# A change to a kernel

A Trainium2 kernel in raw Bass. Each change is traced through the code before it is run; then its result is given, and at the end why.

## The inputs

From the reference program:

~~~python
kernel_name = 'mk_adaln_d2_jaxref_r8_0b6299'
~~~

The reference program's inputs, by name, type and shape:

~~~text
L0_attn_x: float32 [2, 1024, 256]
L0_attn_Wq: float32 [256, 256]
L0_attn_bq: float32 [256]
L0_attn_Wk: float32 [256, 256]
L0_attn_bk: float32 [256]
L0_attn_Wv: float32 [256, 256]
L0_attn_bv: float32 [256]
L0_attn_Wo: float32 [256, 256]
L0_attn_bo: float32 [256]
L0_ffn_Wg: float32 [256, 8]
L0_ffn_w1: float32 [8, 256, 896]
L0_ffn_w3: float32 [8, 256, 896]
L0_ffn_w2: float32 [8, 896, 256]
L0_c: float32 [2, 256]
L0_wmod: float32 [256, 1536]
L1_attn_Wq: float32 [256, 256]
L1_attn_Wk: float32 [256, 256]
L1_attn_Wv: float32 [256, 256]
L1_attn_Wo: float32 [256, 256]
L1_attn_gamma: float32 [16]
L1_attn_beta: float32 [16]
L1_ffn_gate_w: float32 [4, 16, 256]
L1_ffn_expert_w: float32 [4, 16, 256, 256]
L1_c: float32 [2, 256]
L1_wmod: float32 [256, 1536]
~~~

## The kernel

This version passes the check below. Parts that the changes do not touch are left out, as marked.

~~~python
from contextlib import ExitStack
import concourse.bass as bass
from concourse import mybir
F32 = mybir.dt.float32
F32R = mybir.dt.float32r
BF16 = mybir.dt.bfloat16
U32 = mybir.dt.uint32
I32 = mybir.dt.int32
ALU = mybir.AluOpType
ACT = mybir.ActivationFunctionType
AX_X = mybir.AxisListType.X
P = 128
D = 256
KC = D // P
B = 2
S = 1024
TB = S // P
T = B * TB
HN = 16
HD = D // HN
# ... lines 21 to 34 left out
GDEEP = 8
# ... lines 36 to 39 left out
LN_EPS = 1e-5
# ... lines 41 to 45 left out
        self.sem, self.n, self.at = sem, 0, {}
    def plan(self, label, k=1):
        self.n += k
        self.at[label] = self.n
    def wait(self, eng, label):
        eng.wait_ge(self.sem, self.at[label])
def adaln_kernel(nc, x, cT0, wmod0, wqkv0, bqkv0, wo0, bo0, wg, w1, w3, w2,
                 cT1, wmod1, wqkv1, wo1, gamma, beta, gw1, ew1, consts, out):
    ctx = ExitStack()
    with ctx:
# ... lines 56 to 65 left out
        X = sb("X", [P, T, D], F32)
# ... lines 67 to 72 left out
        MOD = sb("MOD", [P, B, 3 * D], F32)
        STAT = sb("STAT", [P, T, 6], F32)
        MV = sb("MV", [P, T, 2], F32)
        SM = sb("SM", [P, 6, T], F32)
        GT2 = sb("GT2", [P, 2, D], F32)
# ... lines 78 to 82 left out
        Q = sb("Q", [P, HN // 2, S], F32R, sa)
        K = [sb("KA", [P, HN // 2, S], F32R, sa), sb("KB", [P, HN // 2, S], F32R, sa)]
        V = sb("V", [P, TB, HN, HD + 1], F32, sa)
# ... lines 86 to 94 left out
        OT = sb("OT", [P, S], F32, sa)
        ON = sb("ON", [P, TB, D], F32, sa)
# ... lines 97 to 102 left out
        MR = sb("MR", [P, 2, 2 * TB * HN], F32, sa)
# ... lines 104 to 112 left out
        sb("BELOW", [P, 3 * (HN // 2) * S + TB * HN * (HD + 1) + 2 * 4 * S], F32, sh)
        HATS = sb("HATS", [P, 4, D], F32, sh)
        sh.close()
        BELOW_W = 3 * (HN // 2) * S + TB * HN * (HD + 1) + 2 * 4 * S + 2 * 2 * KC * P
        sh = ExitStack()
        sb("BELOW2", [P, 3 * (HN // 2) * S + TB * HN * (HD + 1)], F32, sh)
# ... lines 119 to 125 left out
        SUMS = ON[0:32, 0:4, :].rearrange("p a d -> p (a d)")
        SQR = ON[:, :, :].rearrange("p (g a) d -> p g (a d)", g=4)
# ... lines 128 to 131 left out
        MR1 = sb("MR1", [P, 2, 2 * TB * HN], F32, sh)
        sh.close()
        MSQ, RK = [[m[:, n, :].rearrange("p (t w h) -> p t w h", t=TB, w=2) for m in (MR, MR1)] for n in range(2)]
        def v_kept(t):
            return VR[:, t // 4, t // 2 % 2, t % 2 * D:t % 2 * D + D].rearrange("p (h c) -> p h c", h=HN)
        zero_rows = OT[:, 0:2 * D]
        no_slots = MR[:, :, :].rearrange("p a b -> p (a b)")
        TABLE = ON[:, :, :].rearrange("p (a t) d -> p a (t d)", a=2)
        VALL = V[:, :, :, :].rearrange("p t h c -> p (t h c)")
        ANGLES = [VALL[:, n * S:n * S + S] for n in range(2)]
        TURN = MOD[:, 0, 0:P]
# ... lines 143 to 146 left out
        W01 = sb("W01", [P, 2, T], F32, sf)
# ... lines 148 to 189 left out
        R13 = sb("R13", [P, 2, KC, HID], F32, sf)
        RW2 = sb("RW2", [P, HC, D], F32, sf)
        WB = sb("WB", [P, 2, WB_N], F32R, sf)
        HF = sb("HF", [P, T, D], F32, sf)
        GG = sb("GG", [P, HID], F32, sf)
        HH = sb("HH", [P, HC, SLOT], F32R, sf)
        HL = sb("HL", [P, HC, SLOT], F32R, sf)
# ... lines 197 to 203 stand in the diff
            hi, lo, w = (n * 2 * HID, WB_L13 + n * 2 * HID, 2 * HID) if n < 2 else (WB_H2, WB_L2, WB2)
            return WB[:, par, hi:hi + w], WB[:, par, lo:lo + w]
        sg = ExitStack()
        WM1 = sb("WM1", [P, KC, 3 * D], F32, sg)
        HR1 = sb("HR1", [P, 2, D], F32, sg)
        XH = sb("XH", [P, KC, T * P], F32R, sg)
        XL = sb("XL", [P, KC, T * P], F32R, sg)
# ... lines 211 to 218 left out
        EX = sb("EX", [P, T, E1], F32, sg)
# ... lines 220 to 228 left out
        USES = [("A", 0, 0), ("A", 0, 1), ("F", 0), ("A", 1, 0), ("A", 1, 1), ("F", 1)]
# ... lines 230 to 240 left out
        stats_ready = tally("stats_ready")
# ... lines 242 to 245 left out
        mod_ready = tally("mod_ready")
# ... lines 247 to 250 left out
        sq_in = tally("sq_in")
# ... lines 252 to 306 left out
        x_new = tally("x_new")
# ... lines 308 to 338 left out
        gathered = [sem(f"gathered{n}") for n in range(GDEEP)]
        g_first = sem("g_first")
        g_used = sem("g_used")
        q_zero = sem("q_zero")
# ... lines 343 to 363 left out
        for n in range(4):
            mod_w.plan(n, 16)
            mod_mm.plan(n, B)
            mod_ready.plan((n, "rows"), 2 * B if n % 2 else 2)
            for b in range(B):
                mod_ready.plan((n, b))
        for L in range(2):
            w_load.plan(L, 16 * (4 if L else 5))
# ... lines 372 to 380 stand in the diff
                    x_hat.plan((u, t))
                    scaled.plan((u, t))
                tr_done.plan((u, t))
                ht_hi.plan((u, t))
                if u != ("F", 0):
                    ht_lo.plan((u, t))
        for L, b in UNITS:
# ... lines 388 to 451 left out
        def transposes_in_flight(use):
# ... lines 453 to 455 left out
        def tile_transposed(use, t):
            return PS[:, t % transposes_in_flight(use), 0:D]
# ... lines 458 to 494 left out
        for L in range(2):
# ... lines 496 to 498 left out
            for st in STEPS[L]:
# ... lines 500 to 577 left out
                elif st[0] == "add":
                    x_new.plan(("A", L, 0, st[1]))
                    plan.pool += 0.7
            b = B - 1
            for t in range(TB):
# ... lines 583 to 588 left out
                x_new.plan(("A", L, b, t))
            if L == 0:
                for t in range(T):
                    x_new.plan(("F", 0, t))
# ... lines 593 to 625 left out
        def scale_tile(eng, use, t, h, done):
            b = ((0 if use[0] == "F" else use[2] * TB) + t) // TB
            done(eng.tensor_tensor(h, h, MOD[:, b, D:2 * D], ALU.mult))
        def shift_tile(pool, use, t, h):
            b = ((0 if use[0] == "F" else use[2] * TB) + t) // TB
            pool.tensor_tensor(h, h, MOD[:, b, 0:D], ALU.add).then_inc(h_ready.sem, 1)
# ... lines 632 to 643 left out
        def stacked_rows(L, b, g):
# ... lines 645 to 647 left out
            def load(eng, part):
                what, h, r = part
                if what == "none":
                    row = STK * h + MH
                    return eng.dma_start(Q[row:row + 2, 2 * g:2 * g + 2, :].bitcast(F32), slot_mem[0:4 * S // D, :].rearrange(
# ... lines 653 to 656 left out
                dst = (Q if what == "q" else K[h])[STK * h + HD * r:STK * h + HD * r + HD, 2 * g:2 * g + 2, :].bitcast(F32)
# ... lines 658 to 666 left out
        def _(sp):
# ... lines 668 to 670 left out
            def attention_loads(L):
# ... lines 672 to 675 left out
                if L == 0:
# ... lines 677 to 680 left out
                    sp.dma_start(X[:, :, :], x.rearrange("(t p) d -> p t d", p=P)).then_inc(x_load, 16)
# ... lines 682 to 684 left out
            attention_loads(0)
            def staged_out(L, b, c):
                for what in "qk":
                    for h in range(2):
                        cols = slice(512 * h, 512 * h + 512)
                        stg_lo.wait(sp, (L, b, c, what, h))
                        sp.dma_start(qk_mem[b, c, "qk".index(what), :, :, cols],
                                     STGR[:, "qk".index(what), :, cols].bitcast(F32)).then_inc(stg_out[what, h].sem, 16)
            def staged_batches(L):
                staged_out(L, 0, 0)
                staged_out(L, 0, 1)
                for g in range(NQ):
                    for load in stacked_rows(L, 0, g):
                        load(sp)
                    if g < 2:
                        staged_out(L, 1, g)
            sp.wait_ge(zero_t, 1)
            zrows = slot_mem.rearrange("(c p r) d -> c p (r d)", p=P, r=2)
            sp.dma_start(zrows[0], no_slots).then_inc(zero_first, 16)
            sp.wait_ge(rows_init, 6)
            staged_batches(0)
            for st in STEPS[0]:
# ... lines 707 to 713 left out
                for j in range(4):
                    row = STK * (j % 2) + MH
                    sp.dma_start(Q[row:row + 2, 2 * (g % NQ) + j // 2, :].bitcast(F32),
# ... lines 717 to 741 left out
                    slot_rows(s + 2)
                row = slot_at(s)
                sp.wait_ge(y_evac, s + 1)
                sp.dma_start(slot_mem[bass.ds(row, SLOT), :], YO[:, s % 2, :]).then_inc(y_out[s % 2], 16)
            sp.wait_ge(dn_mm, SLOTS + 2)
            sp.wait_ge(up_ready, E0)
            sp.wait_ge(dn_ready, E0)
            for par in range(2):
                sp.wait_ge(y_out[par], 16 * ((SLOTS + 1 - par) // 2))
            attention_loads(1)
            sp.wait_ge(q_zero, 2)
            staged_batches(1)
            st_done.wait(sp, (1, 0) + LAST_ST)
            sp.dma_start(WM1[:, :, :], wmod1[:, 3 * D:].rearrange("(k p) n -> p k n", p=P)).then_inc(mod_w.sem, 16)
            for l in range(L1N):
                sp.dma_start(GR[:, l, :, :], gw1[l].rearrange("(k p) e -> p k e", p=P)).then_inc(gw_load, 16)
            pv_done.wait(sp, (1, 0) + LAST_PV)
            ew_pairs = ew1.rearrange("(n e k p) m -> n k p e m", e=2, k=KC, p=P)
            for par in range(2):
                for k in range(KC):
                    sp.dma_start(ER[:, par, k, :, :], ew_pairs[par, k]).then_inc(er_load[par], 16)
# ... lines 763 to 775 left out
        def _(pool):
            link = Links(pool, pool_chain)
            def ffn_shifts(n, tile_of, tiles=range(T)):
                use = ("F", n)
                mod_ready.wait(pool, (2 * n + 1, "rows"))
                for t in tiles:
                    scaled.wait(pool, (use, t))
                    shift_tile(pool, use, t, tile_of(t))
            def rotate_columns(b):
                def low(n):
                    c, what, h = UNIT_PARTS[n]
                    cols = slice(512 * h, 512 * h + 512)
# ... lines 788 to 791 left out
                for n, (c, what, h) in enumerate(UNIT_PARTS):
                    cols = slice(512 * h, 512 * h + 512)
# ... lines 794 to 800 left out
            def mask(L, b):
                loads = {g + 1: stacked_rows(L, 1, g) for g in range(NQ)}
                for st in STEPS[L]:
# ... lines 804 to 812 left out
                    if st[0] == "add":
                        gated.wait(pool, (L, 0, st[1]))
                        pool.tensor_tensor(X[:, st[1], :], X[:, st[1], :], GT2[:, st[1] % 2, :], ALU.add).then_inc(x_new.sem, 1)
# ... lines 816 to 830 left out
                for t in range(TB):
                    gated.wait(pool, (L, b, t))
                    tile = X[:, b * TB + t, :]
                    pool.tensor_tensor(tile, tile, GT2[:, t % 2, :], ALU.add).then_inc(x_new.sem, 1)
# ... lines 835 to 882 left out
            for par in range(2):
                pool.wait_ge(y_out[par], 16 * ((SLOTS + 1 - par) // 2))
            for t in range(T):
                if t >= GDEEP:
                    pool.wait_ge(g_used, t - GDEEP + 1)
                for c in range(2):
                    pool.indirect_dma_start(G0[:, t % GDEEP, c, :], None, slot_mem[:, :],
                                            bass.IndirectOffsetOnAxis(ap=IX[:, c, t:t + 1], axis=0)
                                            ).then_inc(gathered[t % GDEEP], 16)
            pool.wait_ge(g_used, T)
            for c in range(2):
                pool.memset(Q[:, 4 * c:4 * c + 4, :].bitcast(F32), 0.0).then_inc(q_zero, 1)
            mask(1, 0)
            x_new.wait(pool, ("A", 1, 1, TB - 1))
            pool.wait_ge(gw_hi, 1)
            pool.tensor_tensor(GWL[:, :, :, :], GR[:, :, :, :], GWH[:, :, :, :].bitcast(F32), ALU.subtract).then_inc(gw_lo, 1)
            def low_pair(n, par):
                pool.wait_ge(er_hi, n + 1)
                pool.wait_ge(ex_mm, n * T + T)
                pool.tensor_tensor(EL[:, par, :, :, :], ER[:, par, :, :, :],
                                   EH[:, par, :, :, :].bitcast(F32), ALU.subtract).then_inc(er_lo, 1)
            ffn_shifts(1, lambda t: HR1[:, t % 2, :], range(0, 6))
# ... lines 905 to 911 left out
        def _(act):
            act.wait_ge(loaded, 48)
            act.activation(CS[:, :, :, :], CS[:, :, :, :], ACT.Silu).then_inc(silu_c, 1)
            def high_weights(L):
# ... lines 916 to 918 left out
                act.activation(WH[:, :, :], wraw, ACT.Copy).then_inc(w_hi.sem, 1)
                act.activation(WOH[:, :, :], woraw, ACT.Copy).then_inc(w_hi.sem, 1)
                if L == 0:
                    act.activation(BZ[0:2, :], braw[0:2, :], ACT.Copy).then_inc(w_hi.sem, 1)
                    act.activation(BOZ[0:2, :], boraw[0:2, :], ACT.Copy).then_inc(w_hi.sem, 1)
            def root(use):
                sq_in.wait(act, use)
                act.activation(SM[:, 1, :], SM[:, 0, :], ACT.Sqrt).then_inc(sq_out.sem, 1)
            def hat(use, t, h):
                if t >= 2 and use == ("F", 1):
                    tr_done.wait(act, (use, t - 2))
                act.activation(h, X[:, t, :], ACT.Identity, bias=SM[:, 4, t:t + 1],
                               scale=SM[:, 2, t:t + 1]).then_inc(x_hat.sem, 1)
            def transposed_hi(use, t):
                tr_done.wait(act, (use, t))
                if use == ("F", 0):
                    if t >= 2:
                        act.wait_ge(lg_mm, t - 1)
                    dst = HG[:, t % 2, :, :]
                else:
                    dst = XH[:, :, t * P:(t + 1) * P]
                act.activation(dst, tile_transposed(use, t).rearrange("p (k c) -> p k c", k=KC),
# ... lines 941 to 948 stand in the diff
                    x_tile = b * TB + t
                    act.activation(HAT[t % 4], X[:, x_tile, :], ACT.Identity, bias=SM[:, 4, x_tile:x_tile + 1],
                                   scale=SM[:, 2, x_tile:x_tile + 1]).then_inc(xn_ready.sem, 1)
                if b == 0:
                    w_ready.wait(act, L)
                    mod_mm.wait(act, 2 * L)
                for h in range(2):
                    for k in range(KC):
                        cols = slice(512 * h, 512 * h + 512)
                        ht_raw.wait(act, (L, b, h, k))
                        act.activation(HTT[0][:, k, cols], HTW[:, k, cols], ACT.Copy).then_inc(htt_hi.sem, 1)
            def rotate_columns(b):
                normalised_columns(0, b)
                def high(n):
                    c, what, h = UNIT_PARTS[n]
                    cols = slice(512 * h, 512 * h + 512)
                    y_ready.wait(act, (0, b, c, what, h))
                    act.activation(STG[what][0][:, cols], STG[what][1][:, cols].bitcast(F32), ACT.Copy).then_inc(stg_hi.sem, 1)
                for n, (c, what, h) in enumerate(UNIT_PARTS):
# ... lines 968 to 974 left out
                    if b == 0 and n < NQ:
                        rows_side_of(2, slice(2 * n, 2 * n + 2))
# ... lines 977 to 983 left out
                for t in range(TB):
                    v_mm.wait(act, (0, b, t))
                    act.activation(v_kept(t) if b else V[:, t, :, 0:HD], tile_v(t).rearrange("p (h c) -> p h c", h=HN),
                                   ACT.Copy).then_inc(v_ready.sem, 1)
            def project_columns(L, b):
                normalised_columns(L, b)
                for n, (c, what, h) in enumerate(UNIT_PARTS):
                    u = (L, b, c, what, h)
                    qk_mm.wait(act, u)
                    if c or b:
                        stg_out[what, h].wait(act, (L, b, 0) if c else (L, b - 1, 1))
                    src = PS[:, n % 4, :]
                    act.activation(STG[what][0][:, 512 * h:512 * h + 512], src, ACT.Identity,
                                   bias=BC[:, 0:1]).then_inc(stg_hi.sem, 1)
# ... lines 998 to 1003 stand in the diff
                    pr_done.wait(act, (L, b, t - 2))
                elif b:
                    pr_done.wait(act, (L, 0, TB - 2 + t))
                act.activation(HTH[:, t % 2, :, :], PS[:, bank[(L, b, "ont", t)], 0:D].rearrange("p (k c) -> p k c", k=KC),
                               ACT.Copy).then_inc(ont_hi.sem, 1)
            def attend(L, b):
                for st in STEPS[L]:
# ... lines 1011 to 1013 left out
                    if st[0] == "st" and not on_vector(L, st):
# ... lines 1015 to 1021 left out
                        act.activation(PR[:, k % 2, j, k * P:S], src, ACT.Exp if L == 0 else ACT.Square,
                                       scale=1.0 if L else 0.25).then_inc(p_act.sem, 1)
                    if st[0] == "pv" and st[2] == 4 * st[3] + 3:
# ... lines 1025 to 1028 left out
                        act.activation(OT[:, 512 * c:512 * c + 512], PS[:, 4 + c, :], ACT.Copy).then_inc(o_evac.sem, 1)
                for t in range(TB):
                    output_high(L, B - 1, t)
            def rows_side_of(n, pairs):
                act.activation((Q, K[0], K[1])[n][:, pairs, :], no_slots[:, None, 0:1].to_broadcast([P, pairs.stop - pairs.start, S]),
# ... lines 1034 to 1036 left out
            rows_side_of(0, slice(0, HN // 2))
            act.wait_ge(cvt, 5)
            high_weights(0)
            rows_side_of(1, slice(0, HN // 2))
            act.wait_ge(angle_tr, 2)
            for n in range(2):
                act.activation(TABLE[:, n, :], PS[:, (0, 6)[n]:(2, 8)[n], :].rearrange("p a c -> p (a c)"), ACT.Copy).then_inc(table, 1)
# ... lines 1044 to 1046 left out
            root(("F", 0))
            stats_ready.wait(act, ("F", 0))
            for t in range(T + 4):
                if t < T:
                    hat(("F", 0), t, HF[:, t, :])
                if t >= 4:
                    transposed_hi(("F", 0), t - 4)
            for n in range(3):
                act.wait_ge(wr_load[n], 16)
                act.activation(split_weights(n, 0)[0], raw_weights(n), ACT.Copy).then_inc(ws_hi, 1)
            act.wait_ge(gate_in, 1)
            act.activation(WT[:, 0, :], WT[:, 1, :], ACT.Exp).then_inc(gate_exp, 1)
            def slot_rows_high(s):
                act.wait_ge(xs_tr, s + 1)
                act.activation(XTH[:, :, :], PS[:, 7, 0:D].rearrange("p (k c) -> p k c", k=KC), ACT.Copy).then_inc(xs_hi, 1)
# ... lines 1062 to 1067 left out
            def hidden_high(s, h):
# ... lines 1069 to 1072 left out
                act.activation(HH[:, c0 // P:(c0 + w) // P, :], PS[:, 4 + h, 0:w].rearrange("p (c n) -> p c n", n=P),
                               ACT.Copy).then_inc(hd_hi, 1)
            for n in range(3):
                act.wait_ge(wr_load[n], 32)
                act.activation(split_weights(n, 1)[0], raw_weights(n), ACT.Copy).then_inc(ws_hi, 1)
            slot_rows_high(0)
            for s in range(SLOTS):
                hidden_silu(s, 0)
                hidden_silu(s, 1)
                if s + 1 < SLOTS:
                    slot_rows_high(s + 1)
# ... lines 1084 to 1098 stand in the diff
            act.wait_ge(gw_load, 16 * L1N)
            act.activation(GWH[:, :, :, :], GR[:, :, :, :], ACT.Copy).then_inc(gw_hi, 1)
            def high_pair(n, par, count):
                act.wait_ge(er_load[par], count)
                act.wait_ge(ex_mm, n * T + T)
                act.activation(EH[:, par, :, :, :], ER[:, par, :, :, :], ACT.Copy).then_inc(er_hi, 1)
            def gate_evac(l, c):
                gt_mm.wait(act, (l, c))
                if l:
                    gt_tr.wait(act, (l - 1, c))
                act.activation(LT[:, c * 512:(c + 1) * 512], PS[0:E1, 6, :], ACT.Copy).then_inc(gt_evac.sem, 1)
            def gate_exp_(l, c):
                gt_max.wait(act, (l, c))
                tiles = EX[:, 4 * c:4 * c + 4, :]
                act.activation(tiles, tiles, ACT.Exp).then_inc(gt_exp.sem, 1)
            def layer_input_hi(l, t):
                ln_tr.wait(act, (l, t))
                act.activation(XH[:, :, t * P:(t + 1) * P], PS[:, t % 2, 0:D].rearrange("p (k c) -> p k c", k=KC),
                               ACT.Copy).then_inc(ln_hi.sem, 1)
            root(("F", 1))
            high_pair(0, 0, 32)
            stats_ready.wait(act, ("F", 1))
            run_between(None, {"hat": lambda t: hat(("F", 1), t, HR1[:, t % 2, :]),
                               "hi": lambda t: transposed_hi(("F", 1), t),
# ... lines 1123 to 1133 left out
        def _(dve):
# ... lines 1135 to 1149 left out
            def spread(L):
                dve.tensor_copy(CB[:, :, :, :].rearrange("p k b c -> p (k b) c"),
                                CS[:, L, :, :].rearrange("p k b -> p (k b)")[:, :, None].to_broadcast([P, KC * B, P])
# ... lines 1153 to 1155 left out
            def modulation_rows(n):
                mod_mm.wait(dve, n)
                if n % 2 == 0:
                    src = PS[:, 3, 256:264].rearrange("p (w k b) -> p w k b", w=2, k=KC)
                    dve.tensor_copy(MODT[:, 0, :, :], src[:, 0, :, :]).then_inc(mod_ready.sem, 1)
                    dve.tensor_scalar(MODT[:, 1, :, :], src[:, 1, :, :], 1.0, None, ALU.add).then_inc(mod_ready.sem, 1)
                for b in range(B if n % 2 else 0):
                    src = modulation_of(b)
                    dve.tensor_copy(MOD[:, b, 0:D], src[:, 0:D]).then_inc(mod_ready.sem, 1)
                    dve.tensor_scalar(MOD[:, b, D:2 * D], src[:, D:2 * D], 1.0, None, ALU.add).then_inc(mod_ready.sem, 1)
                mod_ready.wait(dve, (n, "rows"))
# ... lines 1167 to 1177 stand in the diff
                w_load.wait(dve, 1)
                heads = {k: wraw[:, k, 0:2 * D].rearrange("p (h c) -> p h c", c=HD) for k in range(KC)}
                for k in range(KC):
                    link(dve.tensor_tensor(heads[k], heads[k], GB[:, 0, None, :].to_broadcast([P, 2 * HN, HD]), ALU.mult))
                    link(dve.tensor_reduce(FS[:, k, :], heads[k], AX_X, ALU.add))
                    dve.scalar_tensor_tensor(out=heads[k], in0=FS[:, k, :, None].to_broadcast([P, 2 * HN, HD]), scalar=-1.0 / HD,
                                             in1=heads[k], op0=ALU.mult, op1=ALU.add).then_inc(w_folded, 1)
                link(dve.memset(BLK[:, :], 0.0))
                dve.tensor_reduce(BLK[:, 24:32], ident.rearrange("p (h c) -> p h c", c=HD), AX_X, ALU.add)
                link(dve.tensor_reduce(BC[:, 1:2], GB[:, 1, :], AX_X, ALU.add))
                link(dve.tensor_scalar(BC[:, 1:2], BC[:, 1:2], -1.0 / HD, None, ALU.mult))
                link(dve.tensor_scalar(GB[:, 1, :], GB[:, 1, :], BC[:, 1:2], None, ALU.add))
                link(dve.tensor_reduce(FS[:, 2, 0:HD], ident.rearrange("p (h c) -> p c h", c=HD), AX_X, ALU.add))
                link(dve.tensor_tensor(FS[:, 3, 0:HD], FS[:, 2, 0:HD], GB[:, 1, :], ALU.mult))
                dve.tensor_reduce(BC[:, 0:1], FS[:, 3, 0:HD], AX_X, ALU.add).then_inc(w_folded, 1)
# ... lines 1193 to 1196 left out
                for dst, raw in ((BZ, braw), (BOZ, boraw)) if L == 0 else ():
                    dve.scalar_tensor_tensor(out=dst[0:2, :], in0=dst[0:2, :].bitcast(F32), scalar=CST[0:2, C_SC:C_SC + 1],
                                             in1=raw[0:2, :], op0=ALU.mult, op1=ALU.add).then_inc(w_ready.sem, 1)
            def refine(y, v, tmp):
                link(dve.tensor_tensor(tmp, y, y, ALU.mult))
                link(dve.tensor_tensor(tmp, tmp, v, ALU.mult))
                link(dve.tensor_scalar(tmp, tmp, -0.5, 1.5, ALU.mult, ALU.add))
                link(dve.tensor_tensor(y, y, tmp, ALU.mult))
# ... lines 1205 to 1218 stand in the diff
            def transposed_lo(use, t):
                ht_hi.wait(dve, (use, t))
                hi, lo = ((XH[:, :, t * P:(t + 1) * P], XL[:, :, t * P:(t + 1) * P]) if use == ("F", 1)
                          else (HTH[:, t % 2, :, :], HTL[:, t % 2, :, :]))
                dve.tensor_tensor(lo, tile_transposed(use, t).rearrange("p (k c) -> p k c", k=KC), hi.bitcast(F32),
                                  ALU.subtract).then_inc(ht_lo.sem, 1)
            def normalised_columns(L, b):
                if b == 0:
                    mod_mm.wait(dve, 2 * L)
                for h in range(2):
                    cols = slice(512 * h, 512 * h + 512)
# ... lines 1230 to 1235 left out
                        dve.tensor_tensor(HTT[1][:, k, cols], HTW[:, k, cols], HTT[0][:, k, cols],
                                          ALU.subtract).then_inc(htt_lo.sem, 1)
            def project_columns(L, b):
                normalised_columns(L, b)
                for n, (c, what, h) in enumerate(UNIT_PARTS):
                    u = (L, b, c, what, h)
                    sq_ready.wait(dve, u)
# ... lines 1243 to 1250 stand in the diff
                link(dve.reciprocal(RK[b], MSQ[b]))
                if b == 0:
                    dve.tensor_copy(V[:, :, :, HD:HD + 1].rearrange("p t h a -> p t (h a)"), RK[b][:, :, 1, :])
                dve.tensor_scalar(MSQ[b], MSQ[b], Z_EPS * HD, None, ALU.mult).then_inc(rk_ready.sem, 1)
                for t in range(TB):
                    v_mm.wait(dve, (L, b, t))
                    dve.tensor_tensor(v_kept(t) if b else V[:, t, :, 0:HD],
                                      PS[:, (4, 5, 0, 1)[t % 4], 0:D].rearrange("p (h c) -> p h c", h=HN),
                                      RK[b][:, t, 1, :, None].to_broadcast([P, HN, HD]), ALU.mult).then_inc(v_ready.sem, 1)
# ... lines 1260 to 1266 left out
            def rotate_columns(b):
                normalised_columns(0, b)
                def rotate(n):
                    c, what, h = UNIT_PARTS[n]
                    u, cols = (0, b, c, what, h), slice(512 * h, 512 * h + 512)
# ... lines 1272 to 1286 left out
            def output_gate(L, b, t, src):
                pr_done.wait(dve, (L, b, t))
                if t >= 2:
                    x_new.wait(dve, ("A", L, b, t - 2))
                dve.tensor_tensor(GT2[:, t % 2, :], src, MOD[:, b, 2 * D:3 * D], ALU.mult).then_inc(gated.sem, 1)
            def attend(L, b):
                last_max = None
                for st in STEPS[L]:
# ... lines 1295 to 1310 left out
                    if st[0] == "st" and st[1] == GROUPS - 1 and st[3] == 0:
                        x_new.wait(dve, ("A", L, 0, st[2]))
                        tile_statistics(st[2])
# ... lines 1314 to 1328 left out
                    if st[0] == "otr":
# ... lines 1330 to 1342 left out
                        link(dve.reciprocal(rc, sums))
                        cols = slice(64 * (g % NQ), 64 * (g % NQ) + 64)
                        dve.tensor_tensor(ON[:, 4 * half:4 * half + 4, cols].rearrange("p t (j c) -> p t j c", j=4),
                                          src[:, :, :, 0:HD], rc[:, :, :, None].to_broadcast([P, 4, 4, HD]),
                                          ALU.mult).then_inc(on_ready.sem, 1)
                b = B - 1
                for t in range(TB + 3):
# ... lines 1350 to 1353 left out
                    if t >= 3:
                        x_new.wait(dve, ("A", L, b, t - 3))
                        tile_statistics(TB + t - 3)
            spread(0)
            for n, at in enumerate((C_COS, C_SIN)):
                dve.tensor_copy(ANGLES[n].rearrange("p (t h c) -> p t h c", t=TB, h=8),
                                CST[:, at:at + TB * HD].rearrange("p (t c) -> p t c", c=HD)[:, :, None, :]
                                .to_broadcast([P, TB, 8, HD])).then_inc(angles, 1)
# ... lines 1362 to 1367 left out
            for t in range(T):
                last = dve.bn_stats(STAT[:, t, :], X[:, t, :])
            link(last)
            for t in range(T):
                last = dve.bn_aggr(MV[:, t, :], STAT[:, t, :])
            link(last)
            statistics(("A", 0))
# ... lines 1375 to 1377 left out
            statistics(("F", 0))
# ... lines 1379 to 1393 left out
            def choose(b):
                dve.wait_ge(lg_mm, (b + 1) * TB)
                half = slice(b * TB, (b + 1) * TB)
# ... lines 1397 to 1412 left out
            def place(b):
                half = slice(b * TB, (b + 1) * TB)
                dve.wait_ge(route_mm, b + 1)
                dve.tensor_tensor(WIN[:, half, :], PS[:, 6 + b, 64:64 + TB * E0].rearrange("p (t e) -> p t e", t=TB),
                                  EB[:, None, :].to_broadcast([P, TB, E0]), ALU.add)
# ... lines 1418 to 1428 left out
            link(dve.tensor_tensor(CMP[:, :, :], PRE[:, T, :, None].to_broadcast([P, E0, 16]),
                                   THR[:, None, :].to_broadcast([P, E0, 16]), ALU.is_gt))
# ... lines 1431 to 1434 left out
            link(dve.tensor_tensor(SE[:, :, :], SN[:, :, None].to_broadcast([P, SLOTS + 1, E0]),
                                   OF[:, None, 1:E0 + 1].to_broadcast([P, SLOTS + 1, E0]), ALU.is_ge))
            dve.tensor_reduce(RWF[:, 0, :], SE[:, :, :], AX_X, ALU.add)
            link(dve.tensor_tensor(SX[:, :, :], SE[:, :, :], NT[:, None, :].to_broadcast([P, SLOTS + 1, E0]), ALU.mult))
# ... lines 1439 to 1444 left out
            link(dve.tensor_tensor(SE[:, :, :], SE[:, :, :], NE[:, None, :].to_broadcast([P, SLOTS + 1, E0]), ALU.mult))
# ... lines 1446 to 1452 left out
            link(dve.tensor_tensor(PE_[:, :, :], CN[:, None, 1:E0 + 1].to_broadcast([P, E0, E0]),
                                   SN[:, 0:E0, None].to_broadcast([P, E0, E0]), ALU.is_le))
            link(dve.tensor_reduce(LIF[:, 0, :], PE_[:, :, :], AX_X, ALU.add))
            dve.tensor_scalar(LIF[:, 2, :], LIF[:, 0, :], float(E0 - 1), None, ALU.min)
            link(dve.tensor_tensor(PN[:, :, :], PE_[:, :, :], NT[:, None, :].to_broadcast([P, E0, E0]), ALU.mult))
# ... lines 1458 to 1475 left out
            link(dve.reciprocal(W01[:, 0, :], WT[:, 1, :]))
            link(dve.tensor_tensor(W01[:, 1, :], W01[:, 0, :], WT[:, 0, :], ALU.mult))
# ... lines 1478 to 1488 left out
            def hidden_low(s, h):
                dve.wait_ge(hd_hi, s * 2 + h + 1)
                c0, w = HALF[h]
                chunks = slice(c0 // P, (c0 + w) // P)
# ... lines 1493 to 1503 left out
                if s + 1 < SLOTS:
                    slot_rows_low(s + 1)
                if s:
                    slot_output(s - 1)
                hidden_low(s, 0)
                hidden_low(s, 1)
            slot_output(SLOTS - 1)
# ... lines 1511 to 1538 stand in the diff
            def gate_top(l, c):
                gt_tr.wait(dve, (l, c))
                tiles = slice(4 * c, 4 * c + 4)
                dve.tensor_copy(LGT[:, tiles, :], PS[:, 7, 0:4 * E1].rearrange("p (t e) -> p t e", t=4)).then_inc(gt_read.sem, 1)
                gt_read.wait(dve, (l, c))
                for t in range(4 * c, 4 * c + 4):
                    last = dve.max(M8[:, t, :], LGT[:, t, :])
                link(last)
                dve.tensor_tensor(EX[:, tiles, :], LGT[:, tiles, :], M8[:, tiles, 0:1].to_broadcast([P, 4, E1]),
# ... lines 1548 to 1551 left out
                dve.tensor_tensor(MK[:, tiles, :], RPL[:, tiles, :], LGT[:, tiles, :], ALU.not_equal)
            def gate_weights(l, c):
                gt_exp.wait(dve, (l, c))
                tiles = slice(4 * c, 4 * c + 4)
                link(dve.tensor_reduce(SU[:, 0, tiles], EX[:, tiles, :], AX_X, ALU.add))
                link(dve.reciprocal(SU[:, 1, tiles], SU[:, 0, tiles]))
                weights = WD[:, l % 2, tiles, :]
                link(dve.tensor_tensor(weights, EX[:, tiles, :], MK[:, tiles, :], ALU.mult))
                link(dve.tensor_tensor(weights, weights, SU[:, 1, tiles, None].to_broadcast([P, 4, E1]), ALU.mult))
# ... lines 1561 to 1586 left out
            def result(t):
# ... lines 1588 to 1590 left out
                link(dve.tensor_tensor(GT2[:, t % 2, :], AC[:, (L1N - 1) % 2, t, :], MOD[:, t // TB, 2 * D:3 * D], ALU.mult))
                dve.tensor_tensor(OUT_T[:, t % 2, :], X[:, t, :], GT2[:, t % 2, :], ALU.add).then_inc(o_ready, 1)
# ... lines 1593 to 1596 left out
            run_between(None, {"normalise": normalise,
                               "lo": lambda t: transposed_lo(("F", 1), t), **next_parts(0)})
# ... lines 1599 to 1614 left out
        def _(pe):
# ... lines 1616 to 1638 left out
            def normalised_transposes(use, t, h):
                h_ready.wait(pe, (use, t))
                before = t - transposes_in_flight(use)
                if before >= 0:
                    (ht_hi if use == ("F", 0) else ht_lo).wait(pe, (use, before))
                for k in range(KC):
                    ins = pe.transpose(tile_transposed(use, t)[:, k * P:(k + 1) * P], h[:, k * P:(k + 1) * P], ident)
# ... lines 1646 to 1649 left out
            def max_products(L, b, st):
                _, g, i, j = st
                pair, keys = 2 * (g % NQ) + j // 2, K[j % 2]
                if (i, j) == (0, 0):
                    qk_rows[g // NQ][g % NQ].wait(pe, (L, g // NQ))
                for c, (c0, w) in enumerate(max_chunks(i)):
                    free((L, b) + st + (c,))
                    to = bank[(L, b) + st + (c,)]
                    last = c0 + w == (i + 1) * P
                    ins = pe.matmul(PS[:, to, 0:w], Q[:, pair, i * P:(i + 1) * P], keys[:, pair, c0:c0 + w],
                                    start=True, stop=not last, skip_group_check=True)
                    if last:
                        ins = pe.matmul(PS[:, to, w - P:w], IDB[:, :], MQB[:, :], start=False, stop=True,
                                        skip_group_check=True)
                    ins.then_inc(max_mm.sem, 1)
            def normalised_columns(L, b):
                w_ready.wait(pe, L)
                if b and L:
                    rk_ready.wait(pe, (L, b - 1))
# ... lines 1669 to 1674 stand in the diff
                    ins.then_inc(xn_tr.sem, 1)
            def columns_of(L, b, n, to):
                c, what, h = UNIT_PARTS[n]
                at = "qk".index(what) * D + c * P
                cols, tokens = slice(at, at + P), slice(512 * h, 512 * h + 512)
                for k in range(KC):
                    htt_lo.wait(pe, (L, b, h, k))
                exact(to, [(w[:, k, cols], x[:, k, tokens]) for k in range(KC)
                           for w, x in ((WH, HTT[0]), (WL, HTT[0]), (WH, HTT[1]))]).then_inc(qk_mm.sem, 1)
            def v_rows(L, b, t):
                tokens = slice(t * P, (t + 1) * P)
# ... lines 1686 to 1746 left out
            def output_transposes_of(L, b, t):
                free((L, b, "ont", t))
                for k in range(KC):
                    ins = pe.transpose(PS[:, bank[(L, b, "ont", t)], k * P:(k + 1) * P], ON[:, t, k * P:(k + 1) * P], ident)
# ... lines 1751 to 1756 left out
            def attend(L, b):
                for st in STEPS[L]:
# ... lines 1759 to 1777 left out
                    elif st[0] == "st":
# ... lines 1779 to 1782 left out
                        pair, keys = 2 * (g % NQ) + j // 2, K[j % 2]
                        for c in range(2):
# ... lines 1785 to 1787 left out
                            to = bank[key] + (c if k < 4 else 0)
                            ins = pe.matmul(PS[:, to, lo - 512 * c:512], keys[:, pair, k * P:(k + 1) * P], Q[:, pair, lo:hi],
# ... lines 1790 to 1804 left out
                    elif st[0] == "otr":
# ... lines 1806 to 1808 left out
                        for a in range(4):
                            t = 4 * half + a
                            ins = pe.transpose(PS[:, bank[key], a * P:(a + 1) * P], OT[:, t * P:(t + 1) * P], ident)
# ... lines 1812 to 1833 left out
            mod_ready.wait(pe, (0, 1))
# ... lines 1835 to 1838 left out
            for s in range(T + 1):
                if s < T:
                    normalised_transposes(("F", 0), s, HF[:, s, :])
                if s:
                    t = s - 1
                    ht_hi.wait(pe, (("F", 0), t))
# ... lines 1845 to 1849 left out
            for b in range(B):
                pe.wait_ge(route_in, b + 1)
                half = slice(b * TB * E0, (b + 1) * TB * E0)
# ... lines 1853 to 1898 left out
            mod_ready.wait(pe, (1, 1))
# ... lines 1900 to 1904 left out
                if s + 1 < SLOTS:
                    slot_transposes(s + 1)
                if s:
                    moving, ready = weights_of(s - 1)
                    slot_down(s - 1, moving, ready)
                hidden_transposes(s)
            moving, ready = weights_of(SLOTS - 1)
# ... lines 1912 to 1918 stand in the diff
            pe.wait_ge(gw_lo, 1)
            def gate_logits(l, c):
                last = 4 * c + 3
                if l:
                    ln_lo.wait(pe, (l - 1, last))
                else:
                    ht_lo.wait(pe, (("F", 1), last))
                if c or l:
                    gt_evac.wait(pe, (l, c - 1) if c else (l - 1, 3))
                cols = slice(c * 512, (c + 1) * 512)
# ... lines 1929 to 1938 left out
            def product(n, par, t):
                pe.wait_ge(ev_b, n * T + (t + T - 3))
                cols = slice(t * P, (t + 1) * P)
# ... lines 1942 to 1951 left out
            def next_parts(l):
                def first_product(t):
                    if t == 0:
                        pe.wait_ge(er_lo, l * PAIRS + 1)
                        if l == 0:
                            mod_ready.wait(pe, (3, 1))
# ... lines 1958 to 1960 left out
            run_between(None, {"transpose": lambda t: normalised_transposes(("F", 1), t, HR1[:, t % 2, :]), **next_parts(0)})
# ... lines 1962 to 2029 left out
~~~

## The check

Each version is built for the chip and then run in the instruction-level simulator with its race detector on. The run must end, and the outputs must be finite and agree with the reference within bounds. A version can fail by a data race, a semaphore race, a deadlock, NaN or inf, wrong values, a read of memory that it has not written, or a refusal by the build. The simulator fills memory that was never written with NaN and refuses most reads of bytes that still belong to an earlier tile.

## Change 1, to the kernel above

~~~diff
--- before.py
+++ after.py
@@ -197,7 +197,7 @@
         YO = sb("YO", [P, 2, D], F32, sf)
         sf.close()
         G0 = Q[:, 2:6, :].bitcast(F32).rearrange("p h (a c d) -> p (h a) c d", a=2, c=2)
-        GT = ON[:, 4:6, :]
+        GT = OT[:, 2 * D:4 * D].rearrange("p (a d) -> p a d", a=2)
         def raw_weights(n):
             return R13[:, n, :, :].rearrange("p k n -> p (k n)") if n < 2 else RW2[:, :, :].rearrange("p c d -> p (c d)")
         def split_weights(n, par):
@@ -372,9 +372,9 @@
             w_hi.plan(L, 4 if L == 0 else 2)
             w_ready.plan(L, 4 if L == 0 else 2)
         for u in USES:
-            if u[2:] != (1,):
+            if u[0] == "F" or u[1:] != (0, 1):
                 for what in (sq_in, sq_out, stats_ready):
-                    what.plan(u[:2])
+                    what.plan(u if u[1:] in ((1, 0), (1, 1)) else u[:2])
             for t in range(T if u[0] == "F" else 0):
                 h_ready.plan((u, t))
                 if u[0] == "F":
@@ -941,8 +941,8 @@
                                ACT.Copy).then_inc(ht_hi.sem, 1)
             def normalised_columns(L, b):
                 if b == 0:
-                    root(("A", L))
-                stats_ready.wait(act, ("A", L))
+                    root(("A", 1, 0) if L else ("A", 0))
+                stats_ready.wait(act, ("A", 1, b) if L else ("A", 0))
                 for t in range(TB):
                     if t >= 4 or b:
                         xn_tr.wait(act, (L, b, t - 4) if t >= 4 else (L, b - 1, t + 4))
@@ -998,6 +998,18 @@
                     if n >= 4:
                         sum_mm.wait(act, (L, b) + UNIT_PARTS[n - 4])
                     act.activation(SQR[:, n % 4, :], src, ACT.Square, bias=BC[:, 0:1]).then_inc(sq_ready.sem, 1)
+                    if b == 0:
+                        first_expert(TB + n)
+                if b == 0:
+                    root(("A", 1, 1))
+            def first_expert(t):
+                act.wait_ge(gathered[t % GDEEP], 32 * (t // GDEEP + 1))
+                if t >= 2:
+                    act.wait_ge(g_used, t - 1)
+                act.activation(GT[:, t % 2, :], G0[:, t % GDEEP, 0, :], ACT.Copy, scale=W01[:, 0, t:t + 1]).then_inc(g_first, 1)
+            def zero_keys(n):
+                act.activation(K[n % 2][:, n // 2, :].rearrange("p (a c) -> p a c", a=2),
+                               zero_rows[:, None, :].to_broadcast([P, 2, 2 * D]), ACT.Copy)
             def output_high(L, b, t):
                 on_tr.wait(act, (L, b, t))
                 if t >= 2:
@@ -1084,15 +1096,14 @@
                 hidden_high(s, 0)
                 hidden_high(s, 1)
             act.wait_ge(zero_t, 2)
-            for t in range(T):
-                act.wait_ge(gathered[t % GDEEP], 32 * (t // GDEEP + 1))
-                if t >= 2:
-                    act.wait_ge(g_used, t - 1)
-                act.activation(GT[:, t % 2, :], G0[:, t % GDEEP, 0, :], ACT.Copy, scale=W01[:, 0, t:t + 1]).then_inc(g_first, 1)
-                if t == 7:
+            for n in range(7):
+                zero_keys(n)
+            for t in range(TB):
+                first_expert(t)
+                if t == 2:
                     high_weights(1)
-                act.activation(K[t % 2][:, t // 2, :].rearrange("p (a c) -> p a c", a=2),
-                               zero_rows[:, None, :].to_broadcast([P, 2, 2 * D]), ACT.Copy)
+                zero_keys(7 + t)
+            zero_keys(15)
             for b in range(B):
                 project_columns(1, b)
             attend(1, 0)
@@ -1167,11 +1178,12 @@
             def modulation_gate(n, batches=range(B)):
                 for b in batches:
                     gate = modulation_of(b)[:, 2 * D:3 * D]
+                    to = 0 if (n, b) == (2, 1) else 2 * D
                     dve.tensor_scalar(GT2[:, 1, :], gate, 0.0, 2.0, ALU.is_ge, ALU.mult)
                     link(dve.tensor_scalar(GT2[:, 0, :], gate, -1.0, None, ALU.mult))
                     link(dve.tensor_tensor(GT2[:, 0, :], gate, GT2[:, 0, :], ALU.max))
                     link(dve.tensor_scalar(GT2[:, 0, :], GT2[:, 0, :], 0.25, None, ALU.max))
-                    dve.scalar_tensor_tensor(out=MOD[:, b, 2 * D:3 * D], in0=GT2[:, 1, :], scalar=-1.0,
+                    dve.scalar_tensor_tensor(out=MOD[:, b, to:to + D], in0=GT2[:, 1, :], scalar=-1.0,
                                              in1=GT2[:, 0, :], op0=ALU.add, op1=ALU.mult).then_inc(mod_ready.sem, 1)
                     mod_ready.wait(dve, (n, b))
             def fold_feature_map():
@@ -1205,14 +1217,30 @@
             def tile_statistics(t):
                 link(dve.bn_stats(STAT[:, t, :], X[:, t, :]))
                 link(dve.bn_aggr(MV[:, t, :], STAT[:, t, :]))
-            def statistics(use):
-                dve.tensor_scalar(SM[:, 0, :], MV[:, :, 1], LN_EPS, None, ALU.add).then_inc(sq_in.sem, 1)
+            def variances(tiles):
+                dve.tensor_scalar(SM[:, 0, tiles], MV[:, tiles, 1], LN_EPS, None, ALU.add).then_inc(sq_in.sem, 1)
+            def inverse_roots(use, tiles):
                 sq_out.wait(dve, use)
-                link(dve.reciprocal(SM[:, 2, :], SM[:, 1, :]))
-                refine(SM[:, 2, :], SM[:, 0, :], SM[:, 3, :])
-                dve.scalar_tensor_tensor(out=SM[:, 4, :], in0=MV[:, :, 0], scalar=-1.0, in1=SM[:, 2, :],
+                link(dve.reciprocal(SM[:, 2, tiles], SM[:, 1, tiles]))
+                refine(SM[:, 2, tiles], SM[:, 0, tiles], SM[:, 3, tiles])
+                dve.scalar_tensor_tensor(out=SM[:, 4, tiles], in0=MV[:, tiles, 0], scalar=-1.0, in1=SM[:, 2, tiles],
                                          op0=ALU.mult, op1=ALU.mult).then_inc(stats_ready.sem, 1)
                 stats_ready.wait(dve, use)
+            def statistics(use, tiles=slice(0, T)):
+                variances(tiles)
+                inverse_roots(use, tiles)
+            def combine_experts(t):
+                dve.wait_ge(gathered[t % GDEEP], 32 * (t // GDEEP + 1))
+                dve.wait_ge(g_first, t + 1)
+                if t >= 2:
+                    x_new.wait(dve, ("F", 0, t - 2))
+                dve.scalar_tensor_tensor(out=GT2[:, 1, :], in0=G0[:, t % GDEEP, 1, :], scalar=W01[:, 1, t:t + 1], in1=GT[:, t % 2, :],
+                                         op0=ALU.mult, op1=ALU.add).then_inc(g_used, 1)
+                dve.wait_ge(g_used, t + 1)
+                link(dve.tensor_tensor(GT2[:, 0, :], GT2[:, 1, :], MOD[:, t // TB, 2 * D:3 * D], ALU.mult))
+                dve.tensor_tensor(X[:, t, :], X[:, t, :], GT2[:, 0, :], ALU.add).then_inc(x_new.sem, 1)
+                x_new.wait(dve, ("F", 0, t))
+                tile_statistics(t)
             def ffn_scale(n, t, h):
                 x_hat.wait(dve, (("F", n), t))
                 scale_tile(dve, ("F", n), t, h, lambda ins: ins.then_inc(scaled.sem, 1))
@@ -1243,8 +1271,14 @@
                     cols = slice(512 * h, 512 * h + 512)
                     dve.scalar_tensor_tensor(out=STG[what][1][:, cols], in0=PS[:, n % 4, :], scalar=BC[:, 0:1],
                                              in1=STG[what][0][:, cols].bitcast(F32), op0=ALU.add, op1=ALU.subtract).then_inc(stg_lo.sem, 1)
+                    if b == 0:
+                        combine_experts(TB + n)
+                if b == 0:
+                    variances(slice(TB, T))
                 sum_mm.wait(dve, (L, b) + UNIT_PARTS[-1])
                 dve.tensor_copy(SUMS, PS[0:32, 6:8, :].rearrange("p a c -> p (a c)")).then_inc(sums_out.sem, 1)
+                if b == 0:
+                    inverse_roots(("A", 1, 1), slice(TB, T))
                 sums_tr.wait(dve, (L, b))
                 link(dve.tensor_scalar(MSQ[b], PS[:, 6, 0:2 * TB * HN].rearrange("p (t w h) -> p t w h", t=TB, w=2),
                                        1.0 / HD, LN_EPS, ALU.mult, ALU.add))
@@ -1511,28 +1545,19 @@
             for par in range(2):
                 dve.wait_ge(y_out[par], 16 * ((SLOTS + 1 - par) // 2))
             dve.memset(zero_rows, 0.0).then_inc(zero_t, 1)
-            for t in range(T):
-                dve.wait_ge(gathered[t % GDEEP], 32 * (t // GDEEP + 1))
-                dve.wait_ge(g_first, t + 1)
-                if t >= 2:
-                    x_new.wait(dve, ("F", 0, t - 2))
-                dve.scalar_tensor_tensor(out=GT2[:, 1, :], in0=G0[:, t % GDEEP, 1, :], scalar=W01[:, 1, t:t + 1], in1=GT[:, t % 2, :],
-                                         op0=ALU.mult, op1=ALU.add).then_inc(g_used, 1)
-                dve.wait_ge(g_used, t + 1)
-                link(dve.tensor_tensor(GT2[:, 0, :], GT2[:, 1, :], MOD[:, t // TB, 2 * D:3 * D], ALU.mult))
-                dve.tensor_tensor(X[:, t, :], X[:, t, :], GT2[:, 0, :], ALU.add).then_inc(x_new.sem, 1)
-                x_new.wait(dve, ("F", 0, t))
-                tile_statistics(t)
-                if t == 2:
+            fold_feature_map()
+            for t in range(TB):
+                combine_experts(t)
+                if t == 3:
                     modulation_rows(2)
                 if t == 4:
-                    fold_feature_map()
-                if t == 9:
                     low_weights(1)
-            statistics(("A", 1))
+            statistics(("A", 1, 0), slice(0, TB))
             modulation_gate(2)
             for b in range(B):
                 project_columns(1, b)
+                if b == 0:
+                    link(dve.tensor_copy(MOD[:, 1, 2 * D:3 * D], MOD[:, 1, 0:D]))
             attend(1, 0)
             statistics(("F", 1))
             modulation_rows(3)
@@ -1669,6 +1694,8 @@
                 for t in range(TB):
                     if b and t == 4:
                         v_ready.wait(pe, (L, b - 1, 5))
+                    if L and not b and t == 4:
+                        mod_ready.wait(pe, (2, 1))
                     xn_ready.wait(pe, (L, b, t))
                     for k in range(KC):
                         ins = pe.transpose(PS[:, (6, 4)[t // 4] + k, t % 4 * P:(t % 4 + 1) * P], HAT[t % 4][:, k * P:(k + 1) * P], ident)
@@ -1912,7 +1939,6 @@
             slot_down(SLOTS - 1, moving, ready)
             pe.wait_ge(y_evac, SLOTS)
             modulation(2)
-            mod_ready.wait(pe, (2, 1))
             for b in range(B):
                 project_columns(1, b)
             attend(1, 0)
~~~

### Trace

1. The diff in order.
 - `GT` moves from `ON[:, 4:6, :]` to `OT[:, 512:1024]`.
 - The plans of `sq_in`, `sq_out` and `stats_ready` get labels ("A",1,0) and ("A",1,1).
 - ACT's `normalised_columns` takes root and stats by batch in layer 1.
 - ACT's layer-1 `project_columns` gains `first_expert(TB + n)` for b == 0, then `root(("A", 1, 1))`; `first_expert` and `zero_keys` are new.
 - ACT's merge loop shrinks to 8 tiles, with all 16 key clears around it.
 - `modulation_gate(2)` parks batch 1's gate in `MOD[:, 1, 0:D]`.
 - DVE's statistics split by tile slice; `combine_experts` is new.
 - DVE's `project_columns` gains `combine_experts(TB + n)`, `variances` and `inverse_roots`.
 - DVE's merge loop shrinks to 8 tiles, then the gate is copied to its place.
 - PE's wait on `mod_ready` (2,1) moves from before the projections to t == 4 of the transposes.

2. `GT` placement. Does it collide with `zero_rows`? `OT` has S = 1024 columns; `zero_rows` is 0:512 and `GT` 512:1024, reshaped to [P, 2, 256], so they are disjoint. `SQR` covers all of `ON`, which is why the old place would collide with squares now written between merges. The first layer-1 write of `OT` is the `o_evac` evacuation in `attend(1, 0)`, later on ACT. DVE writes `zero_rows` after the `y_out` waits and ACT waits `zero_t` for 2 before touching either half. That closes.

3. Labels. For ("A",0,0), `u[1:]` is (0,0), so `u[:2]` = ("A",0) is planned once; ("A",0,1) is skipped; ("F",0) and ("F",1) plan themselves; ("A",1,0) and ("A",1,1) plan full tuples. Every printed wait, `("A", 1, b) if L else ("A", 0)`, finds a key. Increments come in the same order: (A,1,0) before the projections, (A,1,1) inside b = 0, then F1. No count is off.

4. Gate parking. Tiles 8 to 15 read `MOD[:, 1, 2D:3D]`, the layer-0 gate of batch 1. `modulation_gate(2)` writes b = 0 at 2D, no longer needed after tile 7, and b = 1 at 0:D, so the old gate survives until DVE's copy after the b = 0 projection. The old FFN shift in 0:D has been consumed by the routing path. The copy is wrapped in `link`. Values hold here.

5. SM slices. `root` still runs over all of `SM[:, 0, :]`. At (A,1,0) columns 8 to 15 hold the old F0 variances, finite. At (A,1,1) ACT has waited `sq_in`, so the new ones are there; DVE rereads only its slice. Hats read rows 2 and 4 in the slice of their own batch. This closes on `stats_ready`.

6. First half of the merge. ACT does `zero_keys(0..6)`, then `first_expert(0)`, `zero_keys(7)`, and so on; the last trip t = 7 does `zero_keys(14)`, then 15. That is all 16. At t = 2 `high_weights(1)` depends on the fold, which DVE now finishes before `combine_experts(0)`, with no dependence on ACT's merge. `low_weights(1)` at DVE's t = 4 needs ACT's `w_hi`, issued after `first_expert(2)`, whose need is `g_used` at least 1. No cycle. After this half `g_first` = 8 and `g_used` = 8.

7. Second half: who waits for `g_used` at 16? Pool: `pool.wait_ge(g_used, T)` with T = B * TB = 16, then two `pool.memset(Q[:, 4 * c:4 * c + 4, :]...)` with `.then_inc(q_zero, 1)`. Pool's gathers for t = 8 to 15 need `g_used` of t - 7, that is 1 to 8, so they all issue after the first half. SP: `attention_loads(1)`, `sp.wait_ge(q_zero, 2)`, `staged_batches(1)`, whose first act is `staged_out(1, 0, 0)`. That call is the printed increment of `stg_out[what, h]`, 16 per transfer, for label (1,0,0). So no layer-1 `stg_out` increment can occur before `g_used` reaches 16.

8. Does ACT need such an increment before it can finish `first_expert(15)`? In `project_columns(1, 0)`, for each n:
 - `qk_mm.wait(act, u)`;
 - `if c or b: stg_out[what, h].wait(act, (L, b, 0) if c else (L, b - 1, 1))`;
 - evacuation and square;
 - `if b == 0: first_expert(TB + n)`.
 `staged_batches` shows c takes 0 and 1 for each batch, and each (c, what, h) part is staged. The 2 * 2 * 2 = 8 combinations are n = 0 to 7, also the range that brings `TB + n` up to 15.

9. Trips by hand. With c outermost, n = 0 to 3 (c = 0, b = 0) need no `stg_out`. ACT runs `first_expert(8..11)`, DVE runs `combine_experts(8..11)`, and `g_used` becomes 12. At n = 4, c = 1, ACT waits for `stg_out` label (1,0,0), fifth per semaphore after layer 0's four, a value of 80 if each plan is 16. SP holds at `q_zero` 2, Pool at `g_used` 16. `g_used` can rise past 12 only when DVE's `combine_experts(12)` passes `dve.wait_ge(g_first, 13)`, and that increment is ACT's `first_expert(12)`, behind the wait it is stuck on.

10. Can another order of `UNIT_PARTS`, whose definition is left out, save it? Even if every c = 1 part came as late as possible, the wait of any c = 1 part at n at most 7 precedes that trip's `first_expert(TB + n)`, so at least `first_expert(15)` is behind it, and Pool needs the sixteenth `g_used`. The cycle stands in every order. Could the label have been satisfied by layer 0? Its transfers carry earlier labels of the same tally, and (1,0,0) is reached only by the layer-1 transfer. In the version before, all 16 merges preceded the projection on both ACT and DVE, so `q_zero` came first.

11. PE's moved wait. Transposes t = 0 to 3 go to banks 6 and 7, and t = 4 on to banks 4 and 5, guarded by `mod_ready` (2,1). DVE raises that in `modulation_gate(2)` ahead of the projections. PE issues `modulation(2)` before, so DVE is not held. The exact bank of `modulation_of` is left out, so no race claim is made.

12. Weighing. Labels, `GT`, the parked gate and the SM slices close on printed lines. The loop ACT (`stg_out` of (1,0,0)) to SP (`q_zero`) to Pool (`g_used` 16) to DVE (`g_first`) to ACT has no way out on any schedule and sits within the first layer-1 batch, before an output exists. The only earlier threat is an unseen overlap, with no printed evidence. The forecast is that the run stops with the engines waiting on each other.

Verdict before the run: it deadlocks (chance of passing: 3 in 100).

### Result

The version deadlocked.

~~~text
DeadlockException: Deadlock detected!
simulate(): machine quiescent with 24 timeline(s) still parked — deadlock:
  core 0 I-1557: parked on SemWait { wait: SyncWait { sync_type: semaphore, id: 230, ant_name: Some("q_zero"), wait_mode: sem_ge_imm, wait_value: Some(2), wait_reg: None }, receive_overhead_ns: 0 }
  core 0 I-27087: parked on SemWait { wait: SyncWait { sync_type: semaphore, id: 126, ant_name: Some("sq_ready"), wait_mode: sem_ge_imm, wait_value: Some(5), wait_reg: None }, receive_overhead_ns: 29 }
  core 0 I-3146: parked on SemWait { wait: SyncWait { sync_type: semaphore, id: 229, ant_name: Some("g_used"), wait_mode: sem_ge_imm, wait_value: Some(16), wait_reg: None }, receive_overhead_ns: 35 }
[cut]
~~~

## Trying a fix

Steps 7 to 9 found this cycle: the printed `q_zero` 2 and `g_used` 16 waits are SP's and Pool's, and `sq_ready` 5 is DVE's at n = 4. Only the row loads into `Q` need the clears, so SP's wait belongs after batch 0's `staged_out` calls.

~~~diff
--- before.py
+++ after.py
@@ -694,4 +694,6 @@
                 staged_out(L, 0, 0)
                 staged_out(L, 0, 1)
+                if L:
+                    sp.wait_ge(q_zero, 2)
                 for g in range(NQ):
                     for load in stacked_rows(L, 0, g):
@@ -750,5 +752,4 @@
                 sp.wait_ge(y_out[par], 16 * ((SLOTS + 1 - par) // 2))
             attention_loads(1)
-            sp.wait_ge(q_zero, 2)
             staged_batches(1)
             st_done.wait(sp, (1, 0) + LAST_ST)
~~~

SP now sends the (1,0,0) parts as soon as `stg_lo` allows, so ACT passes n = 4, `g_used` reaches 16 and Pool clears `Q` before any row load. The early transfers touch only `STGR` and `qk_mem`, and `stg_lo` orders them after layer 0. The risk is a fault hidden so far: an unseen overlap of `OT` or `W01` with projection buffers, or a race around the later merges. Chance of passing: 80 in 100.

The patched version passed the check.

The run confirms that letting both batch 0 stagings go ahead of the `q_zero` wait ends the deadlock, and it found none of the hidden faults the forecast feared; it was not run on a chip. The patch cures the fault and gives up no part of the change. That `sq_ready` 5 "is DVE's" is only likely: the message names no engine, and PE's left-out lines may wait for it too.

## Why change 1 failed

The rule comes from the code: a wait must not stand ahead of work that its own increment needs. Before the change, all 16 merges preceded the layer 1 projections on ACT and DVE, so the early `q_zero` wait was harmless. Pool's wait for all merges has to stay, since `G0` lies inside `Q`. A chip would hang too: the Trainium skill's page "Debugging Trainium Hangs" names unsatisfiable semaphore waits as a cause. It was not run there.

The trace in hindsight. The forecast of a deadlock was right, and steps 7 to 10 decided it; their counts hold. Step 9 assumed c outermost although `UNIT_PARTS` is left out. The parked wait on `sq_ready` fits that order, and step 10 showed that the cycle does not depend on it. Step 7's remark that the gathers for t = 8 to 15 all issue after the first half is wrong: by its own counts only the gather for t = 15 needs `g_used` of 8, and the others can issue earlier. The cycle does not rest on it.

Step 4's statement that the old shift was already consumed, and step 11's bank question, rested partly on left-out lines. The patched version keeps the parked gate and the moved `mod_ready` wait, so the check found no fault there.

To carry over. When work that feeds a counter is moved into a later phase, follow each value that the counter now reaches later, its final one included, through every engine that waits for it, and check that none of them gates a transfer or buffer release which the later phase needs before it can reach that value.
